# Instruction order within a pipeline step of the second attention layer, on the Activation, PE, Vector and Pool queues

A Trainium2 kernel in raw Bass, reviewed for correctness before it was run.

## The reference

~~~python
import numpy as np
import jax
import jax.numpy as jnp
def _softmax(x, axis=-1):
    return jax.nn.softmax(x, axis=axis)
def _gelu(x):
    return jax.nn.gelu(x, approximate=True)
def _silu(x):
    return jax.nn.silu(x)
def _sigmoid(x):
    return jax.nn.sigmoid(x)
def _layernorm(x, axis=-1, eps=1e-05):
    m = jnp.mean(x, axis=axis, keepdims=True)
    v = jnp.var(x, axis=axis, keepdims=True)
    return (x - m) / jnp.sqrt(v + eps)
def _scatter_add(tgt, idx, src, axis=0):
    return tgt.at[idx].add(src)
def _segment_sum(src, seg, n):
    return jax.ops.segment_sum(src, seg, n)
kernel_name = 'mk_hybrid_d1_jaxref_r8_485be2'
def setup_inputs(seed: int=0):
    np.random.seed(seed)
    _w = jnp.asarray
    def _L0_attn_a_setup():
        import jax, jax.numpy as jnp
        import numpy as np
        import math
        N_HEADS = 8
        def _head_dirs():
            t = np.array([[(i >> 2 & 1) * 2 - 1, (i >> 1 & 1) * 2 - 1, (i & 1) * 2 - 1] for i in range(8)], dtype=np.float32)
            return jnp.asarray(t / np.sqrt(3.0, dtype=np.float32))
        key = jax.random.key(seed)
        k1, k2, k3, k4 = jax.random.split(key, 4)
        B, T, C = (2, 256, 128)
        x = jax.random.normal(k1, (B, T, C), dtype=jnp.float32)
        w_qkv = jax.random.normal(k2, (C, 3 * C), dtype=jnp.float32) * (1.0 / math.sqrt(C))
        w_out = jax.random.normal(k3, (C, C), dtype=jnp.float32) * (1.0 / math.sqrt(C))
        head_scales = jax.random.normal(k4, (N_HEADS,), dtype=jnp.float32) * 0.1
        return {'x': x, 'w_qkv': w_qkv, 'w_out': w_out, 'head_scales': head_scales}
    _L0_attn_a_in = _L0_attn_a_setup()
    def _L0_attn_b_setup():
        import jax, jax.numpy as jnp
        import numpy as np
        NUM_HEADS = 16
        key = jax.random.key(seed)
        kx, kq, kk, kv = jax.random.split(key, 4)
        N, S, D = (2, 512, 128)
        scale = 1.0 / np.sqrt(D)
        x = jax.random.normal(kx, (N, S, D), dtype=jnp.float32)
        Wq = jax.random.normal(kq, (D, D), dtype=jnp.float32) * scale
        Wk = jax.random.normal(kk, (D, D), dtype=jnp.float32) * scale
        Wv = jax.random.normal(kv, (D, D), dtype=jnp.float32) * scale
        return {'x': x, 'Wq': Wq, 'Wk': Wk, 'Wv': Wv}
    _L0_attn_b_in = _L0_attn_b_setup()
    def _L0_ffn_setup():
        import jax, jax.numpy as jnp
        import numpy as np
        B, S, D, F, E = (2, 256, 128, 512, 8)
        LN_EPS = 1e-05
        def _layer_norm(x, gamma, beta):
            mu = jnp.mean(x, axis=-1, keepdims=True)
            var = jnp.mean(jnp.square(x - mu), axis=-1, keepdims=True)
            return (x - mu) * jax.lax.rsqrt(var + LN_EPS) * gamma + beta
        key = jax.random.key(seed)
        ks = jax.random.split(key, 8)
        def xavier(k, shape):
            fan_in, fan_out = (shape[-1], shape[-2])
            a = jnp.sqrt(6.0 / (fan_in + fan_out))
            return jax.random.uniform(k, shape, jnp.float32, -a, a)
        return {'tgt': jax.random.normal(ks[0], (B, S, D), jnp.float32), 'Wr': xavier(ks[1], (E, D)), 'br': jnp.zeros((E,), jnp.float32), 'W1': xavier(ks[2], (E, F, D)), 'b1': jnp.zeros((E, F), jnp.float32), 'W2': xavier(ks[3], (E, D, F)), 'b2': jnp.zeros((E, D), jnp.float32), 'gamma': jnp.ones((D,), jnp.float32), 'beta': jnp.zeros((D,), jnp.float32)}
    _L0_ffn_in = _L0_ffn_setup()
    _d = {'L0_attn_a_x': _L0_attn_a_in['x'], 'L0_attn_a_w_qkv': _L0_attn_a_in['w_qkv'], 'L0_attn_a_w_out': _L0_attn_a_in['w_out'], 'L0_attn_a_head_scales': _L0_attn_a_in['head_scales'], 'L0_attn_b_Wq': _L0_attn_b_in['Wq'], 'L0_attn_b_Wk': _L0_attn_b_in['Wk'], 'L0_attn_b_Wv': _L0_attn_b_in['Wv'], 'L0_ffn_Wr': _L0_ffn_in['Wr'], 'L0_ffn_br': _L0_ffn_in['br'], 'L0_ffn_W1': _L0_ffn_in['W1'], 'L0_ffn_b1': _L0_ffn_in['b1'], 'L0_ffn_W2': _L0_ffn_in['W2'], 'L0_ffn_b2': _L0_ffn_in['b2'], 'L0_ffn_gamma': _L0_ffn_in['gamma'], 'L0_ffn_beta': _L0_ffn_in['beta']}
    _x0 = _d['L0_attn_a_x']
    _d['L0_attn_a_x'] = jax.random.normal(jax.random.fold_in(jax.random.key(seed), 1), (16, 256, 128), dtype=_x0.dtype)
    del _x0
    return _d
def reference(L0_attn_a_x, L0_attn_a_w_qkv, L0_attn_a_w_out, L0_attn_a_head_scales, L0_attn_b_Wq, L0_attn_b_Wk, L0_attn_b_Wv, L0_ffn_Wr, L0_ffn_br, L0_ffn_W1, L0_ffn_b1, L0_ffn_W2, L0_ffn_b2, L0_ffn_gamma, L0_ffn_beta):
    def _L0_attn_a_ref(x, w_qkv, w_out, head_scales):
        import jax, jax.numpy as jnp
        import numpy as np
        import math
        N_HEADS = 8
        def _head_dirs():
            t = np.array([[(i >> 2 & 1) * 2 - 1, (i >> 1 & 1) * 2 - 1, (i & 1) * 2 - 1] for i in range(8)], dtype=np.float32)
            return jnp.asarray(t / np.sqrt(3.0, dtype=np.float32))
        B, T, C = x.shape
        H = N_HEADS
        hd = C // H
        scale = 1.0 / math.sqrt(hd)
        dirs = _head_dirs()
        qkv = (x @ w_qkv).reshape(B, T, 3, H, hd)
        q = jnp.transpose(qkv[:, :, 0], (0, 2, 1, 3))
        k = jnp.transpose(qkv[:, :, 1], (0, 2, 1, 3))
        v = jnp.transpose(qkv[:, :, 2], (0, 2, 1, 3))
        scores = jnp.einsum('bhqd,bhkd->bhqk', q, k) * scale
        causal = jnp.tril(jnp.ones((T, T), dtype=bool))
        scores = jnp.where(causal[None, None], scores, -jnp.inf)
        q_proj = jnp.einsum('bhtd,hd->bht', q[..., :3], dirs)
        k_proj = jnp.einsum('bhtd,hd->bht', k[..., :3], dirs)
        geo = q_proj[..., :, None] * k_proj[..., None, :]
        scores = scores + head_scales[None, :, None, None] * geo
        attn = jax.nn.softmax(scores, axis=-1)
        out = jnp.einsum('bhqk,bhkd->bqhd', attn, v).reshape(B, T, C)
        return out @ w_out
    def _L0_attn_b_ref(x, Wq, Wk, Wv):
        import jax, jax.numpy as jnp
        import numpy as np
        NUM_HEADS = 16
        N, S, D = x.shape
        H = NUM_HEADS
        hd = D // H
        q = (x @ Wq.T).reshape(N, S, H, hd).transpose(0, 2, 1, 3)
        k = (x @ Wk.T).reshape(N, S, H, hd).transpose(0, 2, 1, 3)
        v = (x @ Wv.T).reshape(N, S, H, hd).transpose(0, 2, 1, 3)
        energy = jnp.einsum('nhqd,nhkd->nhqk', q, k)
        attn = jax.nn.softmax(energy / jnp.sqrt(jnp.float32(hd)), axis=3)
        out = jnp.einsum('nhql,nhld->nhqd', attn, v)
        return out.transpose(0, 2, 1, 3).reshape(N, S, D)
    def _L0_ffn_ref(tgt, Wr, br, W1, b1, W2, b2, gamma, beta):
        import jax, jax.numpy as jnp
        import numpy as np
        B, S, D, F, E = (2, 256, 128, 512, 8)
        LN_EPS = 1e-05
        def _layer_norm(x, gamma, beta):
            mu = jnp.mean(x, axis=-1, keepdims=True)
            var = jnp.mean(jnp.square(x - mu), axis=-1, keepdims=True)
            return (x - mu) * jax.lax.rsqrt(var + LN_EPS) * gamma + beta
        logits = jnp.einsum('bsd,ed->bse', tgt, Wr) + br
        top_v, top_i = jax.lax.top_k(logits, 2)
        top_w = jax.nn.softmax(top_v, axis=-1)
        n_exp = logits.shape[-1]
        router_w = jnp.sum(jax.nn.one_hot(top_i, n_exp, dtype=top_w.dtype) * top_w[..., None], axis=-2)
        h = jnp.einsum('bsd,efd->bsef', tgt, W1) + b1
        h = jax.nn.relu(h)
        o = jnp.einsum('bsef,edf->bsed', h, W2) + b2
        tgt2 = jnp.einsum('bsed,bse->bsd', o, router_w)
        return _layer_norm(tgt + tgt2, gamma, beta)
    x = L0_attn_a_x
    x = x + _L0_attn_a_ref(_layernorm(x, axis=-1), L0_attn_a_w_qkv, L0_attn_a_w_out, L0_attn_a_head_scales)
    x = x + _L0_ffn_ref(_layernorm(x, axis=-1), L0_ffn_Wr, L0_ffn_br, L0_ffn_W1, L0_ffn_b1, L0_ffn_W2, L0_ffn_b2, L0_ffn_gamma, L0_ffn_beta)
    x = x + _L0_attn_b_ref(_layernorm(x, axis=-1), L0_attn_b_Wq, L0_attn_b_Wk, L0_attn_b_Wv)
    x = x + _L0_ffn_ref(_layernorm(x, axis=-1), L0_ffn_Wr, L0_ffn_br, L0_ffn_W1, L0_ffn_b1, L0_ffn_W2, L0_ffn_b2, L0_ffn_gamma, L0_ffn_beta)
    return x
_drawn_inputs = setup_inputs
def setup_inputs(seed=0):
    import zlib
    import numpy as np
    out = dict(_drawn_inputs(seed))
    spreads = {'L0_ffn_br': (0.0, 0.1),
     'L0_ffn_b1': (0.0, 0.1),
     'L0_ffn_b2': (0.0, 0.1),
     'L0_ffn_gamma': (1.0, 0.2),
     'L0_ffn_beta': (0.0, 0.1)}
    factors = {}
    for name, (base, spread) in spreads.items():
        noise = np.random.default_rng([zlib.crc32(name.encode()), seed]).standard_normal(out[name].shape)
        drawn = base * np.exp(spread * noise) if base else spread * noise
        out[name] = jnp.asarray(drawn.astype(out[name].dtype))
    for name, factor in factors.items():
        out[name] = (out[name] * factor).astype(out[name].dtype)
    return out
~~~

## The kernel before

This version passed the check below.

Parts that the change does not touch are left out, as marked.

~~~python
from contextlib import ExitStack
import numpy as np
import concourse.bass as bass
from concourse import mybir
F32 = mybir.dt.float32
BF16 = mybir.dt.bfloat16
I32 = mybir.dt.int32
U32 = mybir.dt.uint32
ACT = mybir.ActivationFunctionType
ALU = mybir.AluOpType
AX = mybir.AxisListType
P = 128
B = 16
T = 256
QC = T // P
NT = B * QC
F = 512
FC = F // P
E = 8
TILE = 256
NJ = (2 * B * T + E * (TILE - 1)) // TILE
SLOTS = 3
CNT = 2 * E + NJ + E + 3
WCOLS = F + FC * P + FC + P
EPS = 1e-5
MASKED = -1.0e30
PIPE = 8
RING = 3
REGION = B * T + TILE
SPARE = NJ - 2 * B * T // TILE
TABLE_AT = 20
TAIL = 22
EARLY = 14
LEVELS = B * T // TILE
FAR = 1000.0
assert EARLY <= (2 * T * (TABLE_AT - 8) - E * (TILE - 1) + TILE - 1) // TILE and LEVELS * E == P
ROW = P + 4
LC = 4
LAST_CHUNKS = NT // LC
PAIRS = 2 * B * T
COMBINE, NORM, PROJECT, STACK, MAXIMA, EXPS, LAST = range(7)
OUTPUT, ROUTE, SEND = (7, 6), (8, 7), (9, 8)
STAGES = 10
FIRST = 3
STAGES_OF = (PIPE + 1, PIPE + 1)
assert NJ % SLOTS == 0
BANK = [dict(mxT=0, oT=1, lnT=0, tT=0, qk=1, lg=0, v=0, onT=0, pr=0, rank=0),
        dict(mxT=0, lnT=0, v=0, qk=1, tT=0, lg=0, oT=0, oT2=1, rank=1)]
LAYERS = [
# ... lines 50 to 70 left out
class Waiting:
    def __init__(self, engine, semaphore):
        self.engine, self.semaphore = engine, semaphore
    def wait_ge(self, name, n, apart=False):
        if isinstance(n, At):
            assert n.c >= 1, (name, n.a, n.c)
            n = val(n)
            if apart:
                n = self.engine.to_reg(n)
                self.engine.wait_ge(self.semaphore("consts_made"), 1)
            self.engine.wait_ge(self.semaphore(name), n)
        elif n > 0:
            self.engine.wait_ge(self.semaphore(name), n)
# ... lines 84 to 94 left out
def build(nc, x_in, w_a, w_o, wq_t, w_b, hs_in, wr, br, wall, gamma, beta, consts, counts, id_in, pads, out):
    with ExitStack() as ctx:
        def sb(name, shape, dt=F32):
            return ctx.enter_context(nc.sbuf_tensor(name, shape, dt))
        def pb(name):
            return ctx.enter_context(nc.psum_tensor(name, [P, 512], F32))
        scr = [nc.dram_tensor(f"scr{i}", (2, 3, P, T), BF16).ap() for i in range(RING)]
        xs = nc.dram_tensor("xs", (E * REGION + SPARE * TILE, ROW), F32).ap()
        ys = nc.dram_tensor("ys", (PAIRS + (E + SPARE) * TILE, P), F32).ap()
# ... lines 104 to 195 left out
        def s_(name):
            if name not in sems:
                sems[name] = ctx.enter_context(nc.semaphore(name))
            return sems[name]
        for name in """consts_in x_in proj_in weights_in consts_made geo_made filled vaug_zero wq_ps wq_made ones_set spare_in
            c_add c_norm c_gam c_bet c_x
            n_stats1 n_stats n_eps n_rstd n_bias ln_ready lnT_ps lnT_sb qk_ps part1 less1 part2 less2 part3 v_ps v_sb
            max_ps max_read mxT_ps m_hi m_lo exp_ps exp_done av_done o_sb oT_ps rden_done on_done onT_ps onT_sb
            pr_ps x_ready t_stats1 t_stats t_eps t_rstd t_bias t_ready tT_ps tT_sb lg_ps lg_done mx8_done ix8_done
            diff e_done oh_done ohb_done den_done w0_done w1_done rank_ps place_done rank_read pick_done
            index_done id_done chain chosen_made table_ps tiles_known pad_known pads_in xT_ps xT_sb idw_done h_ps h_act h_dve y_ps
# ... lines 207 to 234 left out
        def attention_steps(eng, li, step, tiles_done):
            early = 1 - li
            def one(s, m, on_):
                s = s + early
                def more(*turns):
                    if isinstance(s, int) and TAIL <= s < TAIL + len(turns):
                        tiles_done(turns[s - TAIL])
                step(s, m + early, [k + early for k in on_], more)
# ... lines 243 to 251 left out
        CN, LN, TN = 0, 1, 2
# ... lines 253 to 279 left out
        def sp_results(sp, b, slot):
            sp.wait_ge("c_add", b + 1 - RING, apart=True)
            for k in range(2):
                src = ys[ds(b * T + k * B * T, T), :].rearrange("(c p) d -> p c d", p=P)
                nc.sync.dma_start(yg[:, slot, k, :, :], src).then_inc(s_(f"y_in{slot}"), 16)
        def pool_sum(pool, b, slot):
            pool.wait_ge(f"y_in{slot}", nth(b, slot, 0) * 32)
            pool.wait_ge("c_x", b + 1 - RING)
# ... lines 288 to 295 left out
        def early(li, s, on_):
            return li and COMBINE in on_ and MAXIMA not in on_
        def scale(eng, ops, b, slot):
            eng.wait_ge("c_norm", b + 1)
# ... lines 300 to 313 left out
        def both_norms(li, b, V, on_):
            which = ([CN] if COMBINE in on_ and li else []) + ([LN] if NORM in on_ else [])
            return which and slice(which[0], which[-1] + 1), V[0] if li else V[1]
        def misc(li, name, n, rows=P, at=0):
            return pX[BANK[li][name]][0:rows, at:at + n]
        def act_attention(act, li, tiles_done):
            L = LAYERS[li]
            H, hd, G, NB = L["H"], L["hd"], L["groups"], L["banks"]
            e0, g0, o0 = counts_of(li)
            OUT, RTE = OUTPUT[li], ROUTE[li]
            def step(s, m, on_, more):
                b, sl, V = names(li, s, m)
                def exp(st, g, k):
                    if st not in on_:
                        return
# ... lines 329 to 356 left out
                            to = vaug[:, sl[4], :, 0:H, 0:hd]
                            src = misc(li, "v", T).rearrange("p (c h d) -> p c h d", c=QC, d=hd)
                        nc.scalar.copy(to, src).then_inc(s_("v_sb"), 1)
                def ln_columns():
                    if PROJECT in on_:
                        act.wait_ge("lnT_ps", V[2])
                        act.wait_ge("v_ps", V[2] - RING)
                        nc.scalar.copy(lnT[:, sl[2], :], misc(li, "lnT", T)).then_inc(s_("lnT_sb"), 1)
                def experts_input():
                    if RTE in on_:
                        act.wait_ge("id_done", V[RTE] - 2)
                        act_normalise(act, lambda c: tile_of(x, b[RTE], c), lambda c: row[:, sl[RTE], c, 0, 0:P],
                                      TN, "t", V[RTE], sl[RTE]).then_inc(s_("t_ready"), 1)
                def input_columns():
                    if RTE in on_:
                        act.wait_ge("tT_ps", V[RTE])
                        nc.scalar.copy(tT[:, sl[RTE], :], misc(li, "tT", T)).then_inc(s_("tT_sb"), 1)
                def norm():
                    if NORM in on_:
                        act.wait_ge("lnT_ps", V[1] - RING)
                        act_normalise(act, lambda c: tile_of(x, b[1], c), lambda c: ln[:, sl[1], c, :], LN, "n",
                                      V[1], sl[0]).then_inc(s_("ln_ready"), 1)
                def choice():
                    if RTE in on_:
                        act.wait_ge("diff", V[RTE])
                        nc.scalar.activation(dv[:, sl[RTE], 1, :], dv[:, sl[RTE], 0, :], ACT.Exp)\
                            .then_inc(s_("e_done"), 1)
                if li == 0:
                    exp(LAST, 1, 0)
                    experts_input()
                    more(1, 1)
                    exp(LAST, 1, 1)
                    exp(LAST, 1, 2)
                    ln_columns()
                    results(LAST, 0)
                    exp(EXPS, 0, 0)
                    input_columns()
                    more(2, 0)
                    part(0)
                    exp(EXPS, 0, 1)
                    values()
                    if OUT in on_:
                        act.wait_ge("onT_ps", V[OUT])
                        nc.scalar.copy(onT[:, sl[OUT], :], misc(li, "onT", T)).then_inc(s_("onT_sb"), 1)
                    more(1, 2)
                    part(1)
                    exp(EXPS, 0, 2)
                    results(LAST, 1)
                    part(2)
                    norm()
                    choice()
                    more(1, 0)
                else:
                    more(1)
                    results(LAST, 0)
                    exp(LAST, 3, 0)
                    exp(LAST, 3, 1)
                    ln_columns()
                    exp(LAST, 3, 2)
                    exp(LAST, 3, 3)
                    exp(EXPS, 0, 0)
                    part(0)
                    exp(EXPS, 0, 1)
                    values()
                    experts_input()
                    more(1)
                    exp(EXPS, 0, 2)
                    part(1)
                    exp(EXPS, 0, 3)
                    input_columns()
                    more(2)
                    results(LAST, 1)
                    exp(EXPS, 1, 0)
                    exp(EXPS, 1, 1)
                    part(2)
                    exp(EXPS, 1, 2)
                    exp(EXPS, 1, 3)
                    exp(EXPS, 2, 0)
                    choice()
                    exp(EXPS, 2, 1)
                    exp(EXPS, 2, 2)
                    exp(EXPS, 2, 3)
                    norm()
            attention_steps(act, li, step, tiles_done)
        def stacked(b, slot, li):
            n = [16 * L["stacks"] for L in LAYERS]
            return nth(b, slot, 0) * n[li] + len(range(slot, B, RING)) * li * n[0]
        def key_rows(slot, L, j, of, n):
            src = scr[slot][1][j:j + of].rearrange("s (r h) t -> (s r) (h t)", h=L["H"])
            return src.unsqueeze(1).to_broadcast([of * L["hd"], n, L["H"] * T]) if n > 1 else src
        def query_rows(slot, L, n):
            return scr[slot][0][0:n].rearrange("s (r h) t -> r s (h t)", h=L["H"])
        def sp_attention(sp, li, tiles_done):
            L = LAYERS[li]
            H, hd, G, NB = L["H"], L["hd"], L["groups"], L["banks"]
            e0, g0, _ = counts_of(li)
            OUT, RTE = OUTPUT[li], ROUTE[li]
            def step(s, m, on_, more):
                b, sl, V = names(li, s, m)
                if COMBINE in on_:
                    sp_results(sp, b[0], sl[0])
                if EXPS in on_:
                    for i, made in enumerate(("m_hi", "m_lo")):
                        sp.wait_ge(made, V[EXPS], apart=True)
                        nc.sync.dma_start(qst[L["rows"] + i:L["rows"] + i + 1, sl[EXPS], 0:H, :],
                                     mparts[0:2 * H, sl[EXPS], i, :]).then_inc(s_(f"m_in{sl[EXPS]}"), 16)
                if STACK in on_:
                    i3 = sl[3]
                    sp.wait_ge(f"scr_w{i3}", 16 * nth(b[3], i3, li), apart=True)
                    sp.wait_ge("exp_ps", e0 + (b[3] - RING + 1) * G * NB, apart=True)
                    if isinstance(s, int) and s < STACK + RING:
                        sp.wait_ge("ones_set", 2 + li)
                    at = 0
                    for j, of, n in L["with_key"]:
                        rows = n * hd
                        dst = kst[at:at + of * rows, i3, 0:H, :].rearrange("p h t -> p (h t)")
                        nc.sync.dma_start(dst, key_rows(i3, L, j, of, n)).then_inc(s_(f"st_in{i3}"), 16)
                        for _ in range(of):
                            dst = qst[at:at + rows, i3, 0:H, :].rearrange("p h t -> p (h t)")
                            nc.sync.dma_start(dst, query_rows(i3, L, n)).then_inc(s_(f"st_in{i3}"), 16)
                            at += rows
                more(*((3, 5) if not li else (3,)))
                if RTE in on_:
                    sp.wait_ge("t_ready", V[RTE], apart=True)
                    nc.sync.dma_start(row[:, sl[RTE], :, 1, 0:P], row[:, sl[RTE], :, 0, 0:P])\
                        .then_inc(s_(f"t_cp{sl[RTE]}"), 16)
                if PROJECT in on_:
                    i2 = sl[2]
                    sp.wait_ge("part3", V[2], apart=True)
                    if not isinstance(s, int) or b[2] >= RING:
                        sp.wait_ge(f"st_in{i2}", stacked(b[2] - RING, i2, li), apart=True)
# ... lines 488 to 491 left out
        def pe_attention(pe, li, tiles_done):
            L = LAYERS[li]
            H, hd, G, NB, R = L["H"], L["hd"], L["groups"], L["banks"], L["rows"]
            e0, g0, o0 = counts_of(li)
            OUT, RTE = OUTPUT[li], ROUTE[li]
            def mask(dst, m):
                nc.tensor.matmul(dst, identb[:, :], m, start=True, stop=False, skip_group_check=True)
            def step(s, m, on_, more):
                if on_ == [SEND[li]]:
                    return
                b, sl, V = names(li, s, m)
                if li == 0 and isinstance(s, int) and s == MAXIMA:
                    pe.wait_ge("ones_set", 2)
                    pe.wait_ge("consts_made", 1)
# ... lines 506 to 508 left out
                def exp_bank(st, g, k):
# ... lines 510 to 512 left out
                    pe.wait_ge("exp_done", e0 + (b[st] * G + g) * NB + k - 1)
                    if k == 0 and g == 0:
                        pe.wait_ge(f"m_in{sl[st]}", nth(b[st], sl[st], li) * 32)
                    dst = pS[(g * NB + k) % 2]
# ... lines 517 to 530 left out
                def max_bank(g, k):
# ... lines 532 to 534 left out
                    pe.wait_ge("max_read", e0 + (b[4] * G + g) * NB + k - 1)
                    if k == 0 and g == 0:
                        pe.wait_ge(f"st_in{sl[4]}", stacked(b[4], sl[4], li))
                    dst = pM[(g * NB + k) % 2]
# ... lines 539 to 551 left out
                def banks(g, k):
                    max_bank(g, k)
                    if g == 0:
                        exp_bank(LAST, G - 1, k)
                    else:
                        exp_bank(EXPS, g - 1, k)
                def weigh(st, g, kc):
                    if st not in on_:
                        return
# ... lines 561 to 568 left out
                    for j in range(4):
# ... lines 570 to 576 left out
                        mm = nc.tensor.matmul(pO[bank][32 * j:32 * j + 32, at:T], vaug[:, sl[st], kc, slot + j, :], rhs,
                                              start=(kc == 0 and half == 0), stop=(kc == QC - 1 and half == G // 2 - 1),
                                              skip_group_check=True)
                    if kc == QC - 1:
# ... lines 581 to 671 left out
                    nc.tensor.matmul(misc(li, "rank", E, at=E), onesb[:, :], o[:, 0, :],
                                     start=False, stop=False, skip_group_check=True)
                    for c in range(QC):
                        mm = nc.tensor.matmul(misc(li, "rank", E, at=QC * E), onesb[:, :], o[:, c, :],
                                              start=False, stop=(c == QC - 1), skip_group_check=True)
                    mm.then_inc(s_("rank_ps"), 1)
                if li == 0:
                    more(1, 1)
                    banks(0, 0)
                    tokens_back(None)
                    maxima_rows()
                    banks(0, 1)
                    weigh(LAST, 0, 0)
                    ln_columns()
                    banks(0, 2)
                    weigh(LAST, 0, 1)
                    max_bank(1, 0)
                    input_columns()
                    more(1, 1)
                    exp_bank(EXPS, 0, 0)
                    queries_keys()
                    weigh(LAST, 1, 0)
                    logits()
                    more(1, 1)
                    banks(1, 1)
                    values()
                    less(1)
                    weigh(LAST, 1, 1)
                    pe.wait_ge("v_sb", count(4))
                    if OUT in on_:
                        pe.wait_ge("on_done", V[OUT])
                        transposes("onT", lambda c: on[:, sl[OUT], c, :]).then_inc(s_("onT_ps"), 1)
                    more(1, 0)
                    banks(1, 2)
                    if OUT in on_:
                        if isinstance(s, int):
                            pe.wait_ge("weights_in", 16 * 6)
                        pe.wait_ge("onT_sb", V[OUT])
                        for c in range(QC):
                            mm = nc.tensor.matmul(misc(li, "pr", P, at=c * P), onT[:, sl[OUT], c * P:(c + 1) * P],
                                                  wo[:, :], start=True, stop=True)
                        mm.then_inc(s_("pr_ps"), 1)
                    less(2)
                    more(1, 0)
                    ranks()
                else:
                    more(2)
                    banks(0, 0)
                    maxima_rows()
                    banks(0, 1)
                    weigh(LAST, 2, 0)
                    banks(0, 2)
                    ln_columns()
                    banks(0, 3)
                    weigh(LAST, 2, 1)
                    max_bank(1, 0)
                    queries_keys()
                    exp_bank(EXPS, 0, 0)
                    banks(1, 1)
                    values()
                    weigh(LAST, 3, 0)
                    banks(1, 2)
                    less(1)
                    banks(1, 3)
                    input_columns()
                    more(1)
                    weigh(LAST, 3, 1)
                    banks(2, 0)
                    weigh(EXPS, 0, 0)
                    logits()
                    more(1)
                    banks(2, 1)
                    less(2)
                    tokens_back(0)
                    banks(2, 2)
                    weigh(EXPS, 0, 1)
                    banks(2, 3)
                    banks(3, 0)
                    tokens_back(1)
                    banks(3, 1)
                    weigh(EXPS, 1, 0)
                    banks(3, 2)
                    banks(3, 3)
                    weigh(EXPS, 1, 1)
                    ranks()
                if isinstance(s, int) and s == TABLE_AT:
                    pe.wait_ge("max_read", counts_of(li + 1)[0])
                    table(pe, li, 0, pM[0])
            attention_steps(pe, li, step, tiles_done)
        def table(pe, li, part, bank):
            pe.wait_ge("chosen_made", 2 * li + part + 1)
            n = EARLY if part == 0 else NJ - EARLY
            for a in range(2):
                mm = nc.tensor.matmul(bank[0:1, a * NJ:a * NJ + n], value[:, a:a + 1], chosen[:, 0:n],
                                      start=(a == 0), stop=True, skip_group_check=True)
            mm.then_inc(s_("table_ps"), 1)
        def dve_weights(dve):
            nc.vector.tensor_copy(identb[:, :], cst[:, 0, :])
            nc.vector.tensor_scalar(minusb[:, :], cst[:, 0, :], -1.0, None, ALU.mult)
            dve.wait_ge("proj_in", 16 * 2)
            dve.wait_ge("wq_ps", 1)
            nc.vector.tensor_copy(wqkv[0][:, 0, :], pX[0][:, 0:P])
            nc.vector.tensor_scalar(wqkv[1][:, 0, :], wqkv[1][:, 0, :], float(LAYERS[1]["hd"]) ** -0.5, None,
                                    ALU.mult).then_inc(s_("wq_made"), 1)
        def dve_constants():
            nc.vector.tensor_copy(earlier[:, :], cst[:, 3, :])
            nc.vector.tensor_copy(run[:, :], first_row)
            for a in range(4):
                nc.vector.tensor_copy(maskm_n[:, a, :], cst[:, 1, :])
                ins = nc.vector.tensor_copy(maske_n[:, a, :], cst[:, 2, :])
            ins.then_inc(s_("consts_made"), 1)
        def dve_attention(dve, li, tiles_done):
            L = LAYERS[li]
            H, hd, G, NB = L["H"], L["hd"], L["groups"], L["banks"]
            e0, _, _ = counts_of(li)
            OUT, RTE = OUTPUT[li], ROUTE[li]
            TNS = (OUT, RTE)[li]
            def step(s, m, on_, more):
                b, sl, V = names(li, s, m)
                def maxima(g, k):
                    if MAXIMA not in on_:
                        return
                    c, heads = score_banks(L, g)[k]
                    dve.wait_ge("max_ps", e0 + (b[4] * G + g) * NB + k + 1)
                    qc = {"wide": 1, "narrow": 0}.get(c, c)
                    a, n = 2 * heads[0] + qc, len(heads)
                    nc.vector.tensor_reduce(mx[:, sl[4], a:a + 2 * n - 1:2],
                                            pM[(g * NB + k) % 2][:, :].rearrange("p (h w) -> p h w", h=n),
                                            axis=AX.X, op=ALU.max).then_inc(s_("max_read"), 1)
                def norms(i):
                    which, v = both_norms(li, b, V, on_)
                    if not which:
                        return
                    slot = sl[0]
                    if i == -1 and NORM in on_:
                        if li:
                            dve.wait_ge("c_x", V[1] - B, apart=True)
# ... lines 809 to 811 left out
                        ins = dve_stats(lambda c: tile_of(x, b[1], c), LN, slot)
                        if not (COMBINE in on_ and li):
                            ins.then_inc(s_("n_stats1"), 1)
                    elif i == -1:
                        return
                    elif i == 0:
                        if COMBINE in on_ and li:
                            dve.wait_ge("c_add", b[0] + 1, apart=True)
                            dve_stats(lambda c: r[:, sl[0], c, :], CN, slot).then_inc(s_("n_stats1"), 1)
# ... lines 821 to 841 left out
                def choose(i):
# ... lines 843 to 845 left out
                    if i == 0:
                        if li == 0 and isinstance(s, int):
                            dve.wait_ge("weights_in", 16 * 6)
                        dve.wait_ge("lg_ps", v)
# ... lines 850 to 870 left out
                    else:
                        dve.wait_ge("oh_done", v)
                        nc.vector.tensor_tensor(ohb[:, slot, :, :], oh[:, :, 0, :], oh[:, :, 1, :], ALU.add)\
                            .then_inc(s_("ohb_done"), 1)
                def send_to(i):
                    st = SEND[li] if li else RTE
                    if st not in on_:
# ... lines 878 to 915 left out
                    else:
                        dve.wait_ge("m_hi", V[EXPS])
                        nc.vector.scalar_tensor_tensor(out=mparts[0:2 * H, sl[EXPS], 1, :], in0=src, scalar=-1.0,
                                                       in1=mparts[0:2 * H, sl[EXPS], 0, :], op0=ALU.mult,
                                                       op1=ALU.subtract).then_inc(s_("m_lo"), 1)
                def x_ready():
                    if OUT not in on_:
                        return
                    if li:
                        dve.wait_ge("on_done", B + (b[OUT] + 1) * 2)
                        more = on[:, sl[OUT], :, :]
                    else:
                        dve.wait_ge("pr_ps", V[OUT])
                        more = misc(li, "pr", T).rearrange("p (c d) -> p c d", c=QC)
                    nc.vector.tensor_tensor(x[:, tok(b[OUT]), :], x[:, tok(b[OUT]), :], more, ALU.add)\
                        .then_inc(s_("x_ready"), 1)
                def t_stats(i):
                    if TNS in on_ and i < 2:
                        v, slot = V[TNS], sl[TNS]
                        if i == 0:
                            dve.wait_ge("x_ready", v, apart=True)
                            dve_stats(lambda c: tile_of(x, b[TNS], c), TN, slot).then_inc(s_("t_stats1"), 1)
                        elif i == 1:
                            dve.wait_ge("t_stats1", v, apart=True)
                            dve_mean_var(TN, slot).then_inc(s_("t_stats"), 1)
                    if RTE in on_ and i == 2:
                        dve_bias(dve, TN, "t", V[RTE], sl[RTE])
                if isinstance(s, int) and s == TABLE_AT:
                    dve_choose(dve, li, 0)
                if isinstance(s, int) and s == TABLE_AT + 1:
                    dve_table(dve, li, 0, pM[0])
                if li == 0:
                    maxima(0, 0)
                    shift(0)
                    t_stats(2)
                    more(1, 1)
                    shift(1)
                    norms(-1)
                    maxima(0, 1)
                    norms(1)
                    normed(0)
                    more(1, 1)
                    maxima(0, 2)
                    maxima(1, 0)
                    choose(0)
                    norms(2)
                    maxima(1, 1)
                    choose(1)
                    choose(2)
                    more(1, 0)
                    maxima(1, 2)
                    choose(3)
                    choose(4)
                    more(1, 0)
                    x_ready()
                    t_stats(0)
                    t_stats(1)
                    more(1, 1)
                    for i in range(4):
                        send_to(i)
                else:
                    maxima(0, 0)
                    shift(0)
                    shift(1)
                    maxima(0, 1)
                    t_stats(0)
                    maxima(0, 2)
                    t_stats(1)
                    maxima(0, 3)
                    send_to(0)
                    maxima(1, 0)
                    send_to(1)
                    more(1)
                    maxima(1, 1)
                    send_to(2)
                    t_stats(2)
                    maxima(1, 2)
                    send_to(3)
                    more(2)
                    norms(-1)
                    maxima(1, 3)
                    maxima(2, 0)
                    norms(0)
                    choose(0)
                    maxima(2, 1)
                    choose(1)
                    norms(1)
                    maxima(2, 2)
                    choose(2)
                    normed(0)
                    maxima(2, 3)
                    maxima(3, 0)
                    choose(3)
                    maxima(3, 1)
                    choose(4)
                    norms(2)
                    if early(li, s, on_):
                        normalise(dve, nc.vector, b[0], sl[0])
                        scale(dve, nc.vector, b[0], sl[0])
                        shift_and_add(dve, nc.vector, b[0], sl[0])
                    maxima(3, 2)
                    normed(1)
                    maxima(3, 3)
                    more(1)
                    x_ready()
            def with_setup(s, m, on_, more):
                step(s, m, on_, more)
                if li == 0 and s == 1:
                    dve_weights(dve)
                if li == 0 and s == 2:
                    dve_constants()
            attention_steps(dve, li, with_setup, tiles_done)
        def pool_attention(pool, li, tiles_done):
            OUT, RTE, SND = OUTPUT[li], ROUTE[li], SEND[li]
            L = LAYERS[li]
            G, NB = L["groups"], L["banks"]
            e0 = counts_of(li)[0]
            def step(s, m, on_, more):
                b, sl, V = names(li, s, m)
                def paced(st, g, k):
                    if st in on_:
                        pool.wait_ge("exp_done", e0 + (b[st] * G + g) * NB + k + 1, apart=True)
                def number():
                    if SND not in on_:
                        return
                    slot = sl[SND]
                    if li == 0 and isinstance(s, int):
                        pool.wait_ge("weights_in", 16 * 6)
                    pool.wait_ge("index_done", V[SND])
                    if not isinstance(s, int) or b[SND]:
                        pool.wait_ge(f"scat{(slot - 1) % RING}", sent(b[SND] - 1, (slot - 1) % RING, li))
                    pool.wait_ge(f"t_cp{slot}", nth(b[SND], slot, li) * 16)
                    if li == 0 and isinstance(s, int):
                        pool.wait_ge("flags_set", 2)
                    nc.gpsimd.tensor_copy(row[:, slot, :, :, P].bitcast(I32), ids[:, tok(b[SND]), :])\
                        .then_inc(s_("id_done"), 1)
                    pool.wait_ge("id_done", V[SND], apart=True)
                def send(c, k, st, g, bank):
                    if SND not in on_:
                        return
                    slot = sl[SND]
                    paced(st, g, bank)
                    nc.gpsimd.indirect_dma_start(
                        out=xs, out_offset=bass.IndirectOffsetOnAxis(ap=index[:, slot, c, k:k + 1], axis=0),
                        in_=row[:, slot, c, k, :], in_offset=None).then_inc(s_(f"scat{slot}"), 16)
                which, v = both_norms(li, b, V, on_)
                slot = sl[0]
                if COMBINE in on_ and li:
                    pool_sum(pool, b[0], slot)
                if li:
                    if RTE in on_:
                        pool_rstd(pool, TN, "t", V[RTE], sl[RTE])
                    more(0, 2)
                    number()
                    send(0, 0, EXPS, 0, 2)
                    send(0, 1, EXPS, 1, 0)
                    more(1, 1)
                    send(1, 0, EXPS, 1, 2)
                    if which:
                        pool_rstd(pool, which, "n", v, slot)
                    if COMBINE in on_ and li and not early(li, s, on_):
                        normalise(pool, nc.gpsimd, b[0], slot)
                        scale(pool, nc.gpsimd, b[0], slot)
                        shift_and_add(pool, nc.gpsimd, b[0], slot)
                    send(1, 1, EXPS, 2, 2)
                else:
                    more(0, 1, 2)
                    number()
                    send(0, 0, LAST, 1, 0)
                    if which:
                        pool_rstd(pool, which, "n", v, slot)
                    send(0, 1, LAST, 1, 2)
                    more(1, 1, 1)
                    send(1, 0, EXPS, 0, 1)
                    send(1, 1, EXPS, 0, 2)
                    more(2, 0, 0)
                    if OUT in on_:
                        pool_rstd(pool, TN, "t", V[OUT], sl[OUT])
            attention_steps(pool, li, step, tiles_done)
        chained = [0]
        def link(dve, ins):
            chained[0] += 1
            ins.then_inc(s_("chain"), 1)
            dve.wait_ge("chain", chained[0])
        def dve_choose(dve, li, part):
            n0 = B if part else TABLE_AT - 8
            dve.wait_ge("rank_read", B * li + n0)
            if part:
                nc.vector.tensor_copy(pad_row[:, :], run[:, :]).then_inc(s_("pad_known"), 1)
            else:
                for k in range(SLOTS):
                    dve.wait_ge(f"w_in{k}", 16 * (NJ // SLOTS) * li)
            dve.wait_ge("table_ps", 2 * li + part)
            link(dve, nc.vector.scalar_tensor_tensor(out=ct_i[:, :], in0=run[:, :],
                                                     scalar=float(TILE - 1) if part else 0.0, in1=first_row,
                                                     op0=ALU.add, op1=ALU.subtract))
            link(dve, nc.vector.tensor_scalar(ct_s[:, :], ct_i[:, :], TILE.bit_length() - 1, None,
                                              ALU.logical_shift_right))
            link(dve, nc.vector.tensor_copy(tiles[:, :], ct_s[:, :]))
            nc.vector.tensor_scalar(terms[:, 0:E], tiles[:, :], level, None, ALU.min)
            link(dve, nc.vector.scalar_tensor_tensor(out=terms[:, E:2 * E], in0=tiles[:, :], scalar=level, in1=below,
                                                     op0=ALU.is_gt, op1=ALU.mult))
            link(dve, nc.vector.tensor_reduce(place_of[:, :], terms[:, 0:2 * E + part], axis=AX.X, op=ALU.add))
            n = NJ - EARLY if part else EARLY
            nc.vector.tensor_scalar(chosen[:, 0:n], iotaj[:, 0:n], FAR, place_of[:, 0:1], ALU.subtract, ALU.is_equal)\
                .then_inc(s_("chosen_made"), 1)
            if part:
                link(dve, nc.vector.tensor_reduce(total[:, :], tiles[:, :], axis=AX.X, op=ALU.add))
                link(dve, nc.vector.tensor_scalar(past[:, 0:n], iotaj[:, EARLY:NJ], total[:, 0:1], float(E * LEVELS + E),
                                                  ALU.subtract, ALU.add))
                nc.vector.scalar_tensor_tensor(out=spare[:, 0:n], in0=past[:, 0:n], scalar=float(E * LEVELS + E),
                                               in1=past[:, 0:n], op0=ALU.is_ge, op1=ALU.mult)
                link(dve, nc.vector.tensor_copy(run[:, :], first_row))
            else:
                nc.vector.tensor_scalar(taken[:, 0:1], place_of[:, :], 0.0, FAR, ALU.is_lt, ALU.mult)
                link(dve, nc.vector.tensor_scalar(taken[:, 1:2], place_of[:, :], EARLY - FAR, FAR, ALU.is_lt, ALU.mult))
                link(dve, nc.vector.tensor_tensor(taken[:, 2:3], place_of[:, :], taken[:, 0:1], ALU.add))
# ... lines 1133 to 1184 left out
        def pe_experts(pe, li):
# ... lines 1186 to 1194 left out
            def body(j, k):
# ... lines 1196 to 1207 left out
                for f in range(FC):
                    pe.wait_ge("h_dve" if f % 2 else "h_act", (n0 + j) * 2 + f // 2 + 1)
                    for c in range(QC):
                        mm = nc.tensor.matmul(pY[:, c * P:(c + 1) * P], hT[:, f, c * P:(c + 1) * P],
                                              wsl[:, k, F + f * P:F + (f + 1) * P],
                                              start=(f == 0 and c == 0), stop=(f == FC - 1), skip_group_check=True)
                mm.then_inc(s_("y_ps"), 1)
            return Tiles(body)
# ... lines 1216 to 1270 left out
        def pool_experts(pool, li):
            def body(j, k):
# ... lines 1273 to 1277 left out
                at = j - (NJ - NT)
                if li and at >= 0:
                    if at == 0:
                        pool.wait_ge("t_ready", 2 * B)
                    nc.gpsimd.tensor_tensor(x[:, at, :], x[:, at, :], bet[:, 0, :], ALU.add).then_inc(s_("x_bet"), 1)
                at = j - EARLY - 4
                if not li and 0 <= at < 2 * RING:
                    pool_fill_slot(pool, at)
            return Tiles(body)
# ... lines 1287 to 1466 left out
def kernel(**inputs):
# ... lines 1468 to 1472 left out
    D = P
    def by_row(w, H, order=slice(None)):
        return w.reshape(D, H, D // H)[:, order].transpose(0, 2, 1).reshape(D, D)
    HA, HB = LAYERS[0]["H"], LAYERS[1]["H"]
# ... lines 1477 to 1510 left out
    arrays = {
# ... lines 1512 to 1517 left out
        "hs_in": _np.tile(a["L0_attn_a_head_scales"], D // HA).reshape(D, 1),
# ... lines 1519 to 1527 left out
    for name, array in arrays.items():
        array = _np.ascontiguousarray(array)
        given["in_" + name] = array
        aps[name] = nc.dram_tensor("in_" + name, array.shape, _mybir.dt.from_np(array.dtype),
                                   kind="ExternalInput").ap()
    out = nc.dram_tensor("out_x", (B, T, D), F32, kind="ExternalOutput").ap()
# ... lines 1534 to 1537 left out
~~~

## The change

The change reorders work inside one pipeline step of layer 1 so that engines wait less on one another. Activation takes the third exponential bank of group 0 before the expert-input normalisation, and PE does the last weighting of the finishing batch before the input transposes. Vector computes routing statistics and send indices earlier, between the first maxima, so that Pool can number and scatter tokens sooner. Pool serves the routing `rstd` before it sums the two expert results of the incoming batch.

~~~diff
--- before.py
+++ after.py
@@ -417,11 +417,11 @@
                     exp(EXPS, 0, 0)
                     part(0)
                     exp(EXPS, 0, 1)
                     values()
+                    exp(EXPS, 0, 2)
                     experts_input()
                     more(1)
-                    exp(EXPS, 0, 2)
                     part(1)
                     exp(EXPS, 0, 3)
                     input_columns()
                     more(2)
@@ -732,11 +732,11 @@
                     weigh(LAST, 3, 0)
                     banks(1, 2)
                     less(1)
                     banks(1, 3)
+                    weigh(LAST, 3, 1)
                     input_columns()
                     more(1)
-                    weigh(LAST, 3, 1)
                     banks(2, 0)
                     weigh(EXPS, 0, 0)
                     logits()
                     more(1)
@@ -976,23 +976,23 @@
                 else:
                     maxima(0, 0)
                     shift(0)
                     shift(1)
+                    t_stats(0)
                     maxima(0, 1)
-                    t_stats(0)
+                    send_to(0)
                     maxima(0, 2)
+                    send_to(1)
                     t_stats(1)
                     maxima(0, 3)
-                    send_to(0)
+                    send_to(2)
                     maxima(1, 0)
-                    send_to(1)
+                    send_to(3)
                     more(1)
                     maxima(1, 1)
-                    send_to(2)
                     t_stats(2)
+                    more(2)
                     maxima(1, 2)
-                    send_to(3)
-                    more(2)
                     norms(-1)
                     maxima(1, 3)
                     maxima(2, 0)
                     norms(0)
@@ -1001,10 +1001,10 @@
                     choose(1)
                     norms(1)
                     maxima(2, 2)
                     choose(2)
+                    maxima(2, 3)
                     normed(0)
-                    maxima(2, 3)
                     maxima(3, 0)
                     choose(3)
                     maxima(3, 1)
                     choose(4)
@@ -1059,13 +1059,13 @@
                         out=xs, out_offset=bass.IndirectOffsetOnAxis(ap=index[:, slot, c, k:k + 1], axis=0),
                         in_=row[:, slot, c, k, :], in_offset=None).then_inc(s_(f"scat{slot}"), 16)
                 which, v = both_norms(li, b, V, on_)
                 slot = sl[0]
-                if COMBINE in on_ and li:
-                    pool_sum(pool, b[0], slot)
                 if li:
                     if RTE in on_:
                         pool_rstd(pool, TN, "t", V[RTE], sl[RTE])
+                    if COMBINE in on_:
+                        pool_sum(pool, b[0], slot)
                     more(0, 2)
                     number()
                     send(0, 0, EXPS, 0, 2)
                     send(0, 1, EXPS, 1, 0)
~~~

## The check

The check is the build for the chip, then a run in the instruction-level simulator with its race detector on. The run must end, and the outputs must be finite and agree with the reference within bounds. The ways it can end:

A. it passes
B. a data race: two accesses to the same memory (SBUF, PSUM or DRAM) that nothing orders, a PSUM bank conflict among them
C. a semaphore race: a wait that different increments can meet, or an increment or clear that is not ordered with a wait and can change what the wait sees
D. deadlock or hang: instructions wait on each other for ever, whether the build finds the cycle, the simulator stops, or the run times out
E. NaN or inf turns up in an output or on the way
F. wrong values: finite, but they differ from the reference by more than the check allows
G. a read of memory that was never written or still holds another tile's data, or an access out of bounds
H. the build refuses the kernel: no space, an operand or instruction that the hardware rules do not allow, or a check of the builder such as low-precision accumulation
I. the chip stops the program with an error

## The review, before the run

No arithmetic, shape, slot or semaphore target changes; only queue order does. The risks are a new wait cycle, or an ordering that some buffer had only by position. Let step s send batch n, so it routes batch n+1.

**Activation against PE (deadlock).**
- `exp(EXPS, 0, 2)` now precedes `experts_input()`. It needs PE's `banks(1, 2)`, which PE issues before `input_columns()`, the consumer of `t_ready`.
- `banks(1, 2)` needs `max_read` through (1,0) and `exp_done` through EXPS (0,0). Both come earlier on their own queues.
- The wait of `exp` on its output buffer is not shown. In the worst case it needs `weigh(LAST, 3, 1)`. Behind the old `input_columns()` that would have been a cycle, but the weighting moved ahead of it too.
- PE's path to that weighting is `less(1)` (part1, already issued by `part(0)`) and `banks(1, 3)`. The latter needs `max_read` (1,1) and `exp_done` (0,1), and neither is behind `exp(EXPS, 0, 2)`.
- The orders of `exp_done`, `av_done` and `exp_ps` increments are unchanged, because exps and weighs keep their relative order.

**Vector against PE.**
- `send_to(0)` needs the rank sums from the end of PE's previous step. `maxima(0, 0)` already implies PE has passed them.
- The rank bank `pX[1]` is next used by `queries_keys()`, after `max_bank(1, 0)`. Reading it earlier only widens the margin.
- `oh` has no slot, but every `send_to` still precedes this step's `choose`.
- `maxima(2, 3)` before `normed(0)` needs `banks(2, 3)`. PE reaches that after `tokens_back(0)` without needing `on_done`.
- PE's `banks(3, 1)` no longer implies `normed(0)`, but only `weigh(EXPS, 1, 0)` on `pO` follows before `banks(3, 2)` restores the implication. The next step's `pX[0]` writer comes later still.

**Vector against Pool.**
- `pool_rstd` waits on `t_stats(1)`, which needs early maxima, `shift(0)`, `shift(1)`, `send_to(0)`, `send_to(1)` and the previous step's `x_ready`. It needs nothing from `c_add`.
- `norms(0)` waits for `c_add` of this step, after `t_stats(1)` on Vector. So moving `pool_sum` behind `pool_rstd` closes no loop.
- SP's `sp_results` waits for `c_add` of three batches back, so it does not close one either.
- The slots of `r` and `yg` keep their `c_x` and `c_add` waits.
- Pool's rewrite of the TN `rstd` slot is ordered after Activation's read by `t_cp` in the earlier `number()`, not by `pool_sum`.

**Index slot reuse (least trusted).**
- `send_to(3)` used to follow this step's `t_stats(2)` and now precedes it. It writes the index slot last read by the scatter of batch n-3.
- The previous step's `t_stats(2)` waited on `t_rstd`, which Pool gave after `number()` for batch n-2. That `number()` waited on `scat` for batch n-3, through `sent(b[SND] - 1, ...)`.
- So the needed scatter is known complete, with no step to spare. For n = 0, 1, 2 the last users are layer 0's batches 15, 13 and 14, which end before the expert results that layer 1 consumes.

**Same-engine hazards.** Consecutive `send_to` parts still have other Vector work between them in the steady state. `t_stats(0)` and `t_stats(1)` keep their `x_ready` and `t_stats1` waits.

**Tail.** At s = 22 only RTE (batch 15) and SND (batch 14) are on.
- The moved exp and weigh are off, and the `more` totals stay 4 on Activation, PE and Vector.
- Vector now runs `send_to(2)` and `send_to(3)` before `more(1)`, which only brings `index_done` forward.
- `dve_choose` at step 20 still precedes that step's sends and reads `run` after 12 batches, as before.

**Semaphores, bounds, numerics.** Each moved increment keeps its one producer queue and its count per step. No access pattern, dtype or accumulation flag changes.

Chances: A 86, B 5, C 2, D 5, E 0.3, F 0.7, G 0.5, H 0.4, I 0.1.

Forecast: A.

## The result

The version passed the check. It also gave the right result on a Trainium2 chip.

## An earlier try

An earlier version of this change deadlocked:

~~~text
DeadlockException: Deadlock detected!
simulate(): machine quiescent with 48 timeline(s) still parked — deadlock:
  core 0 I-13013: parked on DeviceAcquire { device: Engine { engine: PE, component: WAIT_STAGE }, role: OTHER, parts: DeviceParts { mask: 65535, mode: 0 } }
  core 0 I-13013: parked on SemWait { wait: SyncWait { sync_type: semaphore, id: 184, ant_name: Some("h_act"), wait_mode: sem_ge_imm, wait_value: Some(83), wait_reg: None }, receive_overhead_ns: 29 }
  core 0 I-13014: parked on DeviceAcquire { device: Engine { engine: PE, component: WAIT_STAGE }, role: OTHER, parts: DeviceParts { mask: 65535, mode: 0 } }
  core 0 I-13016: parked on DeviceAcquire { device: Engine { engine: PE, component: WAIT_STAGE }, role: OTHER, parts: DeviceParts { mask: 65535, mode: 0 } }
  core 0 I-13017: parked on DeviceAcquire { device: Engine { engine: PE, component: WAIT_STAGE }, role: OTHER, parts: DeviceParts { mask: 65535, mode: 0 } }
  core 0 I-13019: parked on DeviceAcquire { device: Engine { engine: PE, component: WAIT_STAGE }, role: OTHER, parts: DeviceParts { mask: 65535, mode: 0 } }
[cut]
~~~

From that version to this one:

~~~diff
--- before.py
+++ after.py
@@ -727,21 +727,21 @@
                     max_bank(1, 0)
                     queries_keys()
                     exp_bank(EXPS, 0, 0)
                     banks(1, 1)
                     values()
                     weigh(LAST, 3, 0)
                     banks(1, 2)
                     less(1)
                     banks(1, 3)
-                    more(1)
                     weigh(LAST, 3, 1)
                     input_columns()
+                    more(1)
                     banks(2, 0)
                     weigh(EXPS, 0, 0)
                     logits()
                     more(1)
                     banks(2, 1)
                     less(2)
                     tokens_back(0)
                     banks(2, 2)
                     weigh(EXPS, 0, 1)
~~~

## Which parts matter

Each of these was run through the same check:

- the change without its part at lines 421 to 423 (from `experts_input()`) of the kernel before: passed the check
- the change without its part at lines 736 to 738 (from `input_columns()`) of the kernel before: passed the check
- the change without its part at lines 980 to 994 (from `maxima(0, 1)`) of the kernel before: passed the check

## Why

**PE against Activation in the drain step.** A one-argument `more(...)` acts only when `TAIL <= s < TAIL + len(turns)`, so in layer 1 it acts only at s = 22. By the stage numbers, batch 15 is then in the routing stage and `LAST` is off.

- Activation's order there is `more(1)`, `experts_input()`, `more(1)`, `input_columns()`, `more(2)`. Two expert tiles come before `act.wait_ge("tT_ps", V[RTE])`, and the third comes after it.
- PE's order in the final version is `more(2)`, `input_columns()`, `more(1)`, `logits()`, `more(1)`. PE makes the transposes before its third tile, so Activation reaches its own third tile.

The earlier try broke exactly this. PE's order was `more(2)`, `more(1)`, `weigh(LAST, 3, 1)`, `input_columns()`.

- The third tile preceded `input_columns()` on PE. On Activation, `input_columns()` preceded the third tile.
- PE waited for the third tile's `h_act`. Activation would give it only after `tT_ps`, which PE would give only after that tile.

The message fits. PE is parked on `h_act` at 83, and `(n0 + j) * 2 + f // 2 + 1` equals 83 only for f = 0 and n0 + j = 41. NJ is 10232 // 256 = 39. If n0, which is set in lines left out, is NJ for layer 1, then j = 2, the third tile. Moving `more(1)` below `input_columns()` cured it. Activation's own parked instruction is cut from the message, so that half of the cycle is read from the code.

**The earlier exponential.** `exp(EXPS, 0, 2)` now precedes `experts_input()`.

- Its bank comes from PE's `banks(1, 2)`, through `exp_bank(EXPS, g - 1, k)`. PE issues that before `input_columns()`, its own consumer of the normalised rows.
- Moving `exp(EXPS, 1, 0)` up as well would be unsafe. Its bank is in `banks(2, 0)`, behind `input_columns()`, which would wait for the normalisation behind that exponential (not run).
- The change without its part at lines 736 to 738 passed, with the exponential early and `weigh(LAST, 3, 1)` still behind `input_columns()`. So the exponential does not depend on that weighting.
- The change without its part at lines 421 to 423 passed as well, so neither move needs the other.

**Vector's earlier sends and statistics.**

- `t_stats(0)` waits on `x_ready`, which Vector itself raised in the previous step.
- `send_to` uses ranks that PE's `ranks()` made at the end of the previous step, before the `banks(0, 0)` that `maxima(0, 0)` waits for while `MAXIMA` is on.
- The maxima keep their relative order, so `max_read` counts mean what they did.
- The run without the part at lines 980 to 994 passed, so both orders pass the check. The race detector found no unordered access to the index slot in the final version.

**Pool's sum behind the reciprocal.** On Pool, `pool_rstd(pool, TN, ...)` now precedes `pool_sum`. On Vector, `t_stats(1)` precedes `norms(0)`, which waits `dve.wait_ge("c_add", b[0] + 1, apart=True)`. Had `t_stats(1)` been put behind `norms(0)`, Vector would wait for the sum, and Pool would wait for the statistics before making it (not run).

**Not settled.** The Pool move and the swap of `maxima(2, 3)` with `normed(0)` were not run apart. The waits inside `exp`, `send_to` and PE's `input_columns` stand in lines left out. Nothing shown gives the change in time.

## On a chip

This version also gave the right result on a Trainium2 chip, so no wrong value is in question. One right result does not show that every order holds under other timing: the Trainium skill's VectorE page says a Vector result read by the next Vector instruction without a semaphore can be stale on silicon, and the waits inside the moved `send_to` parts stand in lines left out.

## The review in hindsight

The forecast of A was right. What decided it was placing each moved call against its partner queue: `exp(EXPS, 0, 2)` against `banks(1, 2)` and `input_columns()`, and `pool_rstd` against `t_stats(1)` and `norms(0)`.

The tail check was too weak. "the `more` totals stay 4 on Activation, PE and Vector" proves nothing about order: the earlier try has the same four tiles on PE and deadlocked. Between PE and Activation, what clears the tail is the order of PE's third tile against `input_columns()`, and the printed `more` calls give it.

The least trust went to the index slot, yet the failure shown lies in the tail. The worry that the exponential might need `weigh(LAST, 3, 1)` was a fair hedge. The run without the PE part shows that it does not. The remark that Vector work stands between the `send_to` parts is true, but the check does not seem to turn on it: layer 0 calls them back to back in `for i in range(4): send_to(i)`. Whether the parts need that work on a chip depends on waits in lines left out.

## What to carry to other kernels

When calls are reordered on in-order queues, check the relative order of each produced and consumed item on both queues, not only the totals per step. Do it separately for the drain steps, where work that is idle in the steady state is switched on: here a tile placed ahead of `input_columns()` closed a cycle only there. Write the sequence of the shared items for each engine, and look for a pair that the two engines take in opposite orders while each needs the other's result.
